# A change to a kernel

A Trainium2 kernel in raw Bass. Each change is traced through the code before it is run; then its result is given, and at the end why.

## The inputs

From the reference program:

~~~python
kernel_name = 'mk_seq_preln_d1_jaxref_r4_7fe4c6'
~~~

The reference program's inputs, by name, type and shape:

~~~text
L0_attn_x: float32 [2, 4096, 256]
L0_attn_ln1_g: float32 [256]
L0_attn_ln1_b: float32 [256]
L0_attn_wq: float32 [256, 256]
L0_attn_wk: float32 [256, 256]
L0_attn_wv: float32 [256, 256]
L0_attn_wo: float32 [256, 256]
L0_attn_ln2_g: float32 [256]
L0_attn_ln2_b: float32 [256]
L0_attn_w1: float32 [256, 1024]
L0_attn_w2: float32 [1024, 256]
L0_ffn_CB: float32 [256, 256]
L0_ffn_SCB: float32 [256]
L0_ffn_bias: float32 [256]
~~~

## The kernel

This version passes the check below. Parts that the changes do not touch are left out, as marked.

~~~python
from contextlib import ExitStack
import concourse.bass as bass
from concourse import mybir
F32 = mybir.dt.float32
F32R = mybir.dt.float32r
I8 = mybir.dt.int8
I32 = mybir.dt.int32
ALU = mybir.AluOpType
ACT = mybir.ActivationFunctionType
AX = mybir.AxisListType
P = 128
D = 256
KT = D // P
FF = 1024
MT = FF // P
HEAD = 16
GH = P // HEAD
CHUNK = 512
TT = CHUNK // P
EPS = 1e-5
STEP = 0.1
KVW = P + 1
NDW = P + GH
SLOTS = 4
def wait(eng, sem, value):
    if isinstance(value, int) and value <= 0:
        return
    eng.wait_ge(sem, value)
def hold(eng, held):
    eng.sem_inc(held, 1)
def build(nc, x, ln1_g, ln1_b, wq, wk, wv, wo, ln2_g, ln2_b, w1, w2, cb, scb, bias, out):
    B, S, _ = x.shape
    CHUNKS = B * S // CHUNK
    PER_SEQ = S // CHUNK
    PAIRS = CHUNKS // 2
    x_v = x.rearrange("b s d -> (b s) d").rearrange("(c p j) d -> c p (j d)", p=P, j=TT)
    out_v = out.rearrange("b s d -> (b s) d").rearrange("(c p j) d -> c p (j d)", p=P, j=TT)
    CE = TT * D
    W1_AT, W2_AT, CB_AT = 0, KT * FF, KT * FF + MT * D
    W2ND = CB_AT + KT * D
    SLICES = PAIRS - 2
    SLICE = W2ND // SLICES
    ctx = ExitStack()
    with ctx:
        def sb(name, shape, dt=F32):
            return ctx.enter_context(nc.sbuf_tensor(name, shape, dt))
        def sem(name):
            return ctx.enter_context(nc.semaphore(name))
        def carve(arena):
            at = [0]
            def take(n):
                at[0] += n
                return arena[:, at[0] - n:at[0]]
            return take
        phi = sb("phi_q", [P, CHUNKS * CE])
        w_hi = sb("w_hi", [P, W2ND], F32R)
        w_lo = sb("w_lo", [P, W2ND], F32R)
# ... lines 58 to 60 left out
        kv = sb("kv_blocks", [P, B * KT * NDW])
        phi_now = sb("phi_q_now", [P, CE])
        ident = sb("ident", [P, P])
        mask = sb("head_mask", [P, P])
# ... lines 65 to 71 left out
        mv1 = [sb(f"mean_var_1{p}", [P, TT * 2]) for p in range(2)]
        mv2 = sb("mean_var_2", [P, TT * 2])
        mv3 = sb("mean_var_3", [P, TT * 2])
        u1 = [sb(f"pow_arg_1{p}", [P, 2 * TT]) for p in range(2)]
        sc1 = [sb(f"scale_shift_1{p}", [P, 4 * TT]) for p in range(2)]
        u2, u3, r2, r3 = (sb(n, [P, TT]) for n in ("pow_arg_2", "pow_arg_3", "rstd_2", "rstd_3"))
        st2 = sb("ln0_scale_shift_now", [P, 2 * TT])
        den = sb("den", [P, 2 * KT * GH])
        rden = sb("rden", [P, 2 * KT * GH])
        table_in, table_out = sb("table_in", [1, 2]), sb("table_out", [1, 2])
        k8 = sb("grid_index", [P, 2, CHUNK], I8)
        h_bias = sb("w1_bias_in_steps", [P, MT])
        f_arena = sb("f32_arena", [P, 6 * CE + 4 * D + SLOTS * (D + KT * KVW) + W2ND])
        r_arena = sb("f32r_arena", [P, 10 * CE], F32R)
        take = carve(f_arena)
        x1 = [take(CE) for _ in range(2)]
        n1 = take(CE)
        a1 = take(CE)
        e_q, relu_q = take(CE), take(CE)
        e_k = [take(D) for _ in range(2)]
        relu_k = [take(D) for _ in range(2)]
        phi_k = [take(D) for _ in range(SLOTS)]
        v_one = [take(KT * KVW) for _ in range(SLOTS)]
        w_raw = take(W2ND)
        take = carve(f_arena)
        x2 = [take(CE) for _ in range(2)]
        take(CE)
        xz, xp, xb, ot = (take(CE) for _ in range(4))
        tf = [take(CHUNK) for _ in range(2)]
        scb_b, bias_b = take(D), take(D)
        take(KT * KVW * SLOTS - 2 * D)
        yb, at_, y2, nt = (take(CE) for _ in range(4))
        take = carve(r_arena)
        n_hi, n_lo = zip(*((take(CE), take(CE)) for _ in range(2)))
        wq_hi, wq_lo = take(KT * D), take(KT * D)
        wkv_hi, wkv_lo = take(KT * 2 * D), take(KT * 2 * D)
        take = carve(r_arena)
        h_hi, h_lo, s_hi, s_lo = (take(CE) for _ in range(4))
        t_hi, t_lo = [take(CHUNK) for _ in range(SLOTS)], [take(CHUNK) for _ in range(SLOTS)]
        s0_hi, s0_lo = take(CE), take(CE)
        def spare(c, n):
            return phi[:, (CHUNKS - 1 - c) * CE:(CHUNKS - 1 - c) * CE + n]
        wq_raw, wkv_raw, wo_raw, cb_raw = spare(3, KT * D), spare(2, KT * 2 * D), spare(1, KT * D), spare(0, KT * D)
        zeros = e_q
        psum = ctx.enter_context(nc.psum_tensor("psum", [P, 8, CHUNK], F32))
        def bank(b):
            return psum[:, b, :]
        TP, QB, PP, KV = 0, 2, 4, 6
        AB, BB, SA, SB2 = 0, 2, 4, 6
        def is_chunk(c, n):
            return isinstance(c, int) and c == n
        def of_chunk(c, usual, first):
            return first if is_chunk(c, 0) else usual
        def within(c):
            return not isinstance(c, int) or c < CHUNKS
        names = """held_pool held_vector kv_zeroed ident_made masks_made half_made cb_turned cb_copied wq_hi_done wkv_hi_done wo_hi_done wq_lo_done
            wkv_lo_done tables_ready w2_half xb_half xp_half bn_half mv_half u_half pow_half n_half turned_half s_hi_half s_lo_half cb_half ot_half out_half
# ... lines 129 to 131 left out
            stats_now y_ready phi_copied num_tile den_plus den_inv attn_tile attn_turned s_hi_a s_lo_a
            o_done y2_ready bn2 mv2_ready u2_ready pow2 n2_ready n2_turned h_bias_turned h_bias_ready h_hi_ready h_lo_ready
            w1_tile grid_ready t_ready t_hi_ready t_lo_v t_lo_p w2_tile xz_ready xp_ready bn3 mv3_ready u3_ready
            pow3 n3_ready n3_turned s_hi_c s_lo_c cb_done ot_ready xb_ready out_ready scb_scaled""".split()
        s = {n: sem(n) for n in names}
        loaded = {n: sem("loaded_" + n) for n in "wq wk wv wo cb w1 w2 ln scb bias".split()}
# ... lines 138 to 140 left out
        def fm(a):
            return a.rearrange("p (k n) -> p k n", k=KT)
        def tm(a):
            return a.rearrange("p (j d) -> p j d", j=TT)
        def splits(it):
            return not isinstance(it, int) or it < SLICES
        def half_tm(a, h):
            return a[:, h * (CE // 2):(h + 1) * (CE // 2)]
        def half_fm(a, h):
            return fm(a)[:, :, h * (CHUNK // 2):(h + 1) * (CHUNK // 2)]
        def chunk(a, c, n=CE):
            return a[:, bass.ds(c * n, n)]
        block = ctx.enter_context(nc.Block())
# ... lines 154 to 169 left out
            def load(c, p):
                sp.dma_start(x2[p], x_v[bass.ds(c, 1)].rearrange("a p n -> (a p) n")).then_inc(x2_loaded[p], 16)
            def store(c):
                sp.wait_ge(s["out_ready"], c + 2)
                sp.dma_start(out_v[bass.ds(c, 1)].rearrange("a p n -> (a p) n"), xb).then_inc(stored, 16)
# ... lines 175 to 198 left out
        def _(g):
# ... lines 200 to 204 left out
            def power1(c, p):
                var = mv1[p][:, 1:2 * TT:2]
                wait(g, s["mv1_ready"], c + 1)
                hold(g, s["held_pool"])
                nc.gpsimd.tensor_scalar(u1[p][:, 0:TT], var, 1.0, EPS, ALU.mult, ALU.add)
                nc.gpsimd.tensor_scalar(u1[p][:, TT:2 * TT], var, 1.0 + EPS, EPS * EPS, ALU.mult, ALU.add).then_inc(s["u1_ready"], 1)
                g.wait_ge(s["u1_ready"], c + 1)
                if p == 0 and isinstance(c, int) and c == 0:
                    g.wait_ge(s["half_made"], 1)
                nc.gpsimd.tensor_tensor(sc1[p][:, 0:2 * TT], u1[p][:, :], minus_half[:, :], ALU.pow).then_inc(s["pow1"], 1)
            def low1(c, p):
                wait(g, s["hi1"], c + 1)
                wait(g, s["q_ready"], c)
                nc.gpsimd.tensor_tensor(n_lo[p], a1, n_hi[p].bitcast(F32), ALU.subtract).then_inc(s["lo1"], 1)
# ... lines 219 to 234 left out
            nc.gpsimd.tensor_tensor(wo_lo[:, :], wo_raw, wo_hi[:, :].bitcast(F32), ALU.subtract).then_inc(s["wo_lo_done"], 1)
            def power(c, u, r, mv, ready, arg, done):
                wait(g, s[ready], c + 1)
                hold(g, s["held_pool"])
                nc.gpsimd.tensor_scalar(u[:, :], mv[:, 1:2 * TT:2], 1.0, EPS, ALU.mult, ALU.add).then_inc(s[arg], 1)
                g.wait_ge(s[arg], c + 1)
                nc.gpsimd.tensor_tensor(r[:, :], u[:, :], minus_half[:, 0:TT], ALU.pow).then_inc(s[done], 1)
            def first_norm(c, p, turn):
                wait(g, s["y_ready"], c)
                hold(g, s["held_pool"])
                nc.gpsimd.tensor_copy(st2[:, :], chunk(stats_all, c, 2 * TT)).then_inc(s["stats_now"], 1)
                g.wait_ge(s["stats_now"], c + 1)
                g.wait_ge(x2_loaded[p], turn * 16 + 16)
                wait(g, s["y2_ready"], c)
                hold(g, s["held_pool"])
                for j in range(TT):
                    i = nc.gpsimd.tensor_scalar(tm(yb)[:, j], tm(x2[p])[:, j], st2[:, j:j + 1], st2[:, TT + j:TT + j + 1],
                                                ALU.mult, ALU.add)
                i.then_inc(s["y_ready"], 1)
            def mlp_low(c, m):
                n = c * (MT // 2) + m // 2
                wait(g, s["t_hi_ready"], c * MT + (m + 1))
                nc.gpsimd.tensor_tensor(t_lo[m % SLOTS], tf[m % 2], t_hi[m % SLOTS].bitcast(F32), ALU.subtract).then_inc(s["t_lo_p"], 1)
            def body(i, p, turn, prv, main, nxt, nn):
                if main:
                    mlp_low(i, 0)
                if prv:
                    power(i - 1, u3, r3, mv3, "mv3_ready", "u3_ready", "pow3")
                if main:
                    wait(g, s["xp_ready"], i)
                    g.wait_ge(s["y2_ready"], i + 1)
                    nc.gpsimd.tensor_tensor(xz, x2[p], y2, ALU.add).then_inc(s["xz_ready"], 1)
                    mlp_low(i, 2)
                if nxt:
                    power(i + 1, u2, r2, mv2, "mv2_ready", "u2_ready", "pow2")
                if main:
                    mlp_low(i, 4)
                if nn:
                    first_norm(i + 2, p, turn + 1)
                if main:
                    mlp_low(i, 6)
                if prv:
                    wait(g, stored, i * 16)
                    nc.gpsimd.tensor_tensor(tm(xb), tm(xp), bias_b.unsqueeze(1).to_broadcast([P, TT, D]),
                                            ALU.add).then_inc(s["xb_ready"], 1)
                if prv:
                    g.wait_ge(s["ot_ready"], i + 2)
                    g.wait_ge(s["xb_ready"], i + 2)
                    nc.gpsimd.tensor_tensor(xb, ot, xb, ALU.add).then_inc(s["out_ready"], 1)
# ... lines 284 to 312 left out
            for h in range(2):
                g.wait_ge(s["mv_half"], h + 1)
                nc.gpsimd.tensor_scalar(u3[:, 2 * h:2 * h + 2], mv3[:, 4 * h + 1:4 * h + 4:2], 1.0, EPS, ALU.mult, ALU.add).then_inc(s["u_half"], 1)
                g.wait_ge(s["u_half"], h + 1)
                nc.gpsimd.tensor_tensor(r3[:, 2 * h:2 * h + 2], u3[:, 2 * h:2 * h + 2], minus_half[:, 0:2], ALU.pow).then_inc(s["pow_half"], 1)
            g.wait_ge(stored, CHUNKS * 16)
            for h in range(2):
                nc.gpsimd.tensor_tensor(half_tm(xb, h).rearrange("p (j d) -> p j d", j=TT // 2),
                                        half_tm(xp, h).rearrange("p (j d) -> p j d", j=TT // 2),
                                        bias_b.unsqueeze(1).to_broadcast([P, TT // 2, D]), ALU.add).then_inc(s["xb_half"], 1)
        @block.scalar
        def _(a):
            act = nc.scalar.activation
            a.dma_start(wkv_raw.rearrange("p (k n) -> p k n", k=KT)[:, :, 0:D], wk.rearrange("(k p) n -> p k n", p=P)).then_inc(loaded["wk"], 16)
            a.dma_start(wkv_raw.rearrange("p (k n) -> p k n", k=KT)[:, :, D:2 * D], wv.rearrange("(k p) n -> p k n", p=P)).then_inc(loaded["wv"], 16)
            with nc.allow_non_contiguous_dma(reason="256 gains and biases, once"):
                for n, v in enumerate((ln1_g, ln1_b, ln2_g, ln2_b)):
                    a.dma_start(lnp[:, n * KT:(n + 1) * KT], v.rearrange("(k p) -> p k", p=P)).then_inc(loaded["ln"], 16)
# ... lines 331 to 342 left out
            a.wait_ge(loaded["ln"], 4 * 16)
            def gain(c, ready, src_bank, dst, row, done):
                wait(a, s[ready], c + 1)
                for k in range(KT):
                    i = act(fm(dst)[:, k], bank(src_bank + k), ACT.Identity,
                            scale=lnp[:, 2 * row * KT + k:2 * row * KT + k + 1],
                            bias=lnp[:, (2 * row + 1) * KT + k:(2 * row + 1) * KT + k + 1])
                i.then_inc(s[done], 1)
            def gain1(c):
                wait(a, s["hi1"], c)
                wait(a, s["lo1"], c)
                gain(c, "n1_turned", TP, a1, 0, "a1_ready")
# ... lines 355 to 362 left out
            def k_tile(c, j):
                t = c * TT + j
                pb = bank(PP + j % 2)
                a.wait_ge(s["kv_tile"], t + 1)
                a.wait_ge(s["phi_k_done"], t + (SLOTS - 1))
                act(e_k[j % 2], pb[:, 0:D], ACT.Exp)
                act(relu_k[j % 2], pb[:, 0:D], ACT.Relu).then_inc(s["exp_k"], 1)
                a.wait_ge(s["kv_done"], t + 1)
                act(v_one[j].rearrange("p (k n) -> p k n", k=KT)[:, :, 0:P],
                    pb[:, D:2 * D].rearrange("p (k n) -> p k n", k=KT), ACT.Copy).then_inc(s["kv_tile_read"], 1)
            def q_chunk(c):
                a.wait_ge(s["q_ready"], c + 2)
                wait(a, s["phi_q_ready"], c + 1)
                act(e_q, psum[:, QB:QB + KT, :].rearrange("p k n -> p (k n)"), ACT.Exp)
                act(relu_q, psum[:, QB:QB + KT, :].rearrange("p k n -> p (k n)"), ACT.Relu).then_inc(s["q_exp"], 1)
            def copy_phi(c):
                wait(a, s["num_tile"], c * TT)
                act(phi_now[:, :], chunk(phi, c), ACT.Copy).then_inc(s["phi_copied"], 1)
            def high(c, turned, b, done):
                b = of_chunk(c, b, AB)
                dst = s0_hi if done == "s_hi_a" and is_chunk(c, 0) else s_hi
                a.wait_ge(s[turned], c + 1)
                for k in range(KT):
                    act(fm(dst)[:, k], bank(b + k), ACT.Copy).then_inc(s[done], 1)
            def high_h(c):
                b = of_chunk(c, SB2, AB)
                a.wait_ge(s["n2_turned"], c + 1)
                wait(a, s["w1_tile"], c * MT)
                for k in range(KT):
                    act(fm(h_hi)[:, k], bank(b + k), ACT.Copy,
                        scale=lnp[:, 2 * KT + k:2 * KT + k + 1]).then_inc(s["h_hi_ready"], 1)
            def pair(it):
                if splits(it):
                    act(w_hi[:, bass.ds(it * SLICE, SLICE)], w_raw[:, bass.ds(it * SLICE, SLICE)], ACT.Copy).then_inc(s["w_hi_done"], 1)
                for p in range(2):
# ... lines 398 to 408 left out
                    if is_chunk(c, CHUNKS - 3):
                        high(0, "attn_turned", SB2, "s_hi_a")
                    if is_chunk(c, CHUNKS - 1):
                        high_h(0)
# ... lines 413 to 419 left out
            a.wait_ge(s["h_bias_ready"], 1)
            def quantise(c, m):
                a.wait_ge(s["w1_tile"], c * MT + (m + 1))
                act(k8[:, m % 2], bank(AB + m % 2), ACT.Identity, scale=1.0 / STEP,
                    bias=h_bias[:, m:m + 1]).then_inc(s["grid_ready"], 1)
            def gelu(c, m):
                n = c * MT + m
                a.wait_ge(s["grid_ready"], n + 3)
                wait(a, s["t_lo_p" if m % 2 == 0 else "t_lo_v"], c * (MT // 2) + m // 2)
                act(tf[m % 2], k8[:, m % 2], ACT.Gelu_apprx_tanh, scale=STEP)
                a.wait_ge(s["w2_tile"], n + 1)
                act(t_hi[m % SLOTS], k8[:, m % 2], ACT.Gelu_apprx_tanh, scale=STEP).then_inc(s["t_hi_ready"], 1)
            def mlp(c, m):
                quantise(c, m)
                gelu(c, m)
            def body(i, prv, main, nxt, nn, o_before_c):
                if main:
                    mlp(i, 0)
                    quantise(i, 1)
                if nxt:
                    wait(a, s["cb_done"], i + 1)
                    high(i + 1, "attn_turned", SB2, "s_hi_a")
                if main:
                    gelu(i, 1)
                    mlp(i, 2)
                    mlp(i, 3)
                if nn:
                    copy_phi(i + 2)
                if main:
                    quantise(i, 4)
                if prv:
                    a.wait_ge(s["o_done"], o_before_c)
                    high(i - 1, "n3_turned", SA, "s_hi_c")
                if main:
                    gelu(i, 4)
                    mlp(i, 5)
                    mlp(i, 6)
                if nxt:
                    high_h(i + 1)
                if main:
                    mlp(i, 7)
            body(0, False, True, True, True, 0)
            with a.Fori(1, CHUNKS - 2) as i:
                body(i, True, True, True, True, i + 2)
            body(CHUNKS - 2, True, True, True, False, CHUNKS)
            body(CHUNKS - 1, True, True, False, False, CHUNKS)
            a.wait_ge(s["cb_done"], CHUNKS + 1)
            for h in range(2):
                a.wait_ge(s["turned_half"], h + 1)
                act(half_fm(s_hi, h), bank(SA + h).rearrange("p (k n) -> p k n", k=KT), ACT.Copy).then_inc(s["s_hi_half"], 1)
        @block.vector
        def _(v):
            ve = nc.vector
            ve.memset(table_in[:, :], 0.0).then_inc(s["tables_ready"], 1)
            ve.memset(zeros[:, 0:KT * KVW], 0.0).then_inc(s["kv_zeroed"], 1)
            for t in v_one:
                i = ve.memset(t.rearrange("p (k n) -> p k n", k=KT)[:, :, P:KVW], 1.0)
            i.then_inc(s["ones_made"], 1)
            v.sem_inc(s["phi_k_done"], SLOTS)
            v.sem_inc(s["ot_ready"], 2)
            v.sem_inc(s["phi_q_ready"], 1)
            def stats(c, src, scratch, mv, first, done):
                sums(src, scratch, first)
                mean_var(c, scratch, mv, first, done)
            def sums(src, scratch, first):
                for j in range(TT):
                    i = ve.bn_stats(scratch[:, 6 * j:6 * j + 6], tm(src)[:, j])
                i.then_inc(s[first], 1)
            def mean_var(c, scratch, mv, first, done):
                v.wait_ge(s[first], c + 1)
                hold(v, s["held_vector"])
                for j in range(TT):
                    i = ve.bn_aggr(mv[:, 2 * j:2 * j + 2], scratch[:, 6 * j:6 * j + 6])
                i.then_inc(s[done], 1)
            def stats1(c, p, turn):
                v.wait_ge(x1_loaded[p], 16 * (turn + 1))
                stats(c, x1[p], bn, mv1[p], "bn1", "mv1_ready")
            def norm1(c, p):
# ... lines 498 to 507 left out
                for j in range(TT):
                    i = ve.tensor_scalar(tm(n1)[:, j], tm(x1[p])[:, j], sc1[p][:, TT + j:TT + j + 1],
                                         sc1[p][:, 3 * TT + j:3 * TT + j + 1], ALU.mult, ALU.add)
                i.then_inc(s["n1_ready"], 1)
            def high1(c, p):
                v.wait_ge(s["a1_ready"], c + 1)
                wait(v, s["q_ready"], c)
                ve.tensor_copy(n_hi[p], a1).then_inc(s["hi1"], 1)
            def phi_key(c, j):
                t = c * TT + j
                v.wait_ge(s["exp_k"], t + 1)
                v.wait_ge(s["kv_done"], t + 1)
                ve.scalar_tensor_tensor(out=phi_k[j], in0=e_k[j % 2], scalar=1.0, in1=relu_k[j % 2],
                                        op0=ALU.min, op1=ALU.add).then_inc(s["phi_k_done"], 1)
            def phi_query(c):
                v.wait_ge(s["q_exp"], c + 2)
                ve.scalar_tensor_tensor(out=chunk(phi, c), in0=e_q, scalar=1.0, in1=relu_q,
                                        op0=ALU.min, op1=ALU.add).then_inc(s["phi_q_ready"], 1)
            def flag_column(first, n, col):
                ve.tensor_reduce(flag_cols[:, col:col + 1], flag_cols[:, first:first + n], AX.X, ALU.max).then_inc(s["flag_max"], 1)
            def flag_value(b, turns, done):
                v.wait_ge(s["flag_turned"], turns)
                ve.tensor_reduce(flags[0:1, turns - 1:turns], psum[0:1, b, 0:P], AX.X, ALU.max).then_inc(s[done], 1)
            stats1(0, 0, 0)
            v.wait_ge(s["wq_hi_done"], 1)
# ... lines 533 to 548 left out
            def finalize(seq):
                v.wait_ge(s["kv_done"], SLOTS + (seq + 1) * PER_SEQ * TT)
                src = bank(KV + seq)[:, 0:KT * KVW].rearrange("p (k n) -> p k n", k=KT)
                blocks = kv[:, seq * KT * NDW:(seq + 1) * KT * NDW].rearrange("p (k n) -> p k n", k=KT)
                ve.tensor_tensor(blocks[:, :, 0:P], src[:, :, 0:P], mask[:, :].unsqueeze(1).to_broadcast([P, KT, P]), ALU.mult)
                for k in range(KT):
                    i = ve.tensor_scalar(blocks[:, k, P:NDW], mask8[:, :], src[:, k, P:KVW], None, ALU.mult)
                i.then_inc(s["kv_ready"], 1)
            def attend(c, half):
                n = c * 2 + half
                b = of_chunk(c, SA, AB)
                src = [bank(b + r)[:, 0:KT * NDW].rearrange("p (k n) -> p k n", k=KT) for r in range(2)]
                dens = psum[:, b:b + 2, 0:KT * NDW].rearrange("p b (k n) -> p b k n", k=KT)[:, :, :, P:NDW]
                v.wait_ge(s["num_tile"], n * 2 + 2)
                ve.tensor_scalar(den[:, :].rearrange("p (b k h) -> p b k h", b=2, k=KT), dens, 1e-6, None,
                                 ALU.add).then_inc(s["den_plus"], 1)
                v.wait_ge(s["den_plus"], n + 1)
                ve.reciprocal(rden[:, :], den[:, :]).then_inc(s["den_inv"], 1)
                v.wait_ge(s["den_inv"], n + 1)
                wait(v, s["attn_turned"], c)
                for r in range(2):
                    ve.tensor_tensor(tm(at_)[:, 2 * half + r].rearrange("p (k h e) -> p k h e", k=KT, h=GH),
                                     src[r][:, :, 0:P].rearrange("p k (h e) -> p k h e", h=GH),
                                     rden[:, r * 2 * GH:(r + 1) * 2 * GH].rearrange("p (k h) -> p k h", k=KT)
                                     .unsqueeze(3).to_broadcast([P, KT, GH, HEAD]),
                                     ALU.mult).then_inc(s["attn_tile"], 1)
            def normalise(c, src, mv, r, powered, done):
                v.wait_ge(s[powered], c + 1)
                for j in range(TT):
                    i = ve.tensor_scalar(tm(nt)[:, j], tm(src)[:, j], mv[:, 2 * j:2 * j + 1], r[:, j:j + 1],
                                         ALU.subtract, ALU.mult)
                i.then_inc(s[done], 1)
            def two(b):
                return psum[:, b:b + 2, :].rearrange("p k n -> p (k n)")
            def mlp_low(c, m):
                v.wait_ge(s["t_hi_ready"], c * MT + (m + 1))
                ve.tensor_tensor(t_lo[m % SLOTS], tf[m % 2], t_hi[m % SLOTS].bitcast(F32), ALU.subtract).then_inc(s["t_lo_v"], 1)
            def low(c, b, ready, done):
                hi_, lo_ = (s0_hi, s0_lo) if done == "s_lo_a" and is_chunk(c, 0) else (s_hi, s_lo)
                for k in range(KT):
                    v.wait_ge(s[ready], c * KT + (k + 1))
                    ve.tensor_tensor(fm(lo_)[:, k], bank(b + k), fm(hi_)[:, k].bitcast(F32), ALU.subtract).then_inc(s[done], 1)
            def attn_low(c):
                low(c, of_chunk(c, SB2, AB), "s_hi_a", "s_lo_a")
            def first_residual(c):
                v.wait_ge(s["o_done"], c + 1)
                v.wait_ge(s["y_ready"], c + 1)
                wait(v, s["xz_ready"], c)
                ve.tensor_tensor(y2, two(of_chunk(c, SB2, AB)), yb, ALU.add).then_inc(s["y2_ready"], 1)
                v.wait_ge(s["y2_ready"], c + 1)
                stats(c, y2, bn, mv2, "bn2", "mv2_ready")
            def norm2(c):
                v.wait_ge(s["mv2_ready"], c + 1)
                normalise(c, y2, mv2, r2, "pow2", "n2_ready")
            def low_h(c):
                b = of_chunk(c, SB2, AB)
                for k in range(KT):
                    v.wait_ge(s["h_hi_ready"], c * KT + (k + 1))
                    ve.scalar_tensor_tensor(out=fm(h_lo)[:, k], in0=bank(b + k), scalar=lnp[:, 2 * KT + k:2 * KT + k + 1],
                                            in1=fm(h_hi)[:, k].bitcast(F32), op0=ALU.mult,
                                            op1=ALU.subtract).then_inc(s["h_lo_ready"], 1)
            def body(i, prv, main, nxt, nn):
                if prv:
                    c = i - 1
                    v.wait_ge(s["w2_tile"], c * MT + (MT + SLOTS))
                    v.wait_ge(s["xz_ready"], c + 1)
                    v.wait_ge(s["xb_ready"], i + 1)
                    ve.tensor_tensor(xp, two(BB), xz, ALU.add).then_inc(s["xp_ready"], 1)
                    v.wait_ge(s["xp_ready"], c + 1)
                    sums(xp, bn_b, "bn3")
                if nxt:
                    attn_low(i + 1)
                if prv:
                    mean_var(i - 1, bn_b, mv3, "bn3", "mv3_ready")
                if main:
                    mlp_low(i, 1)
                if prv:
                    v.wait_ge(s["mv3_ready"], i)
                    normalise(i - 1, xp, mv3, r3, "pow3", "n3_ready")
                if main:
                    mlp_low(i, 3)
                if nxt:
                    first_residual(i + 1)
                if prv:
                    low(i - 1, SA, "s_hi_c", "s_lo_c")
                if nxt:
                    norm2(i + 1)
                if prv:
                    v.wait_ge(s["cb_done"], i + 2)
                    wait(v, s["out_ready"], i)
                    ve.tensor_tensor(tm(ot), two(SA).rearrange("p (j d) -> p j d", j=TT),
                                     scb_b.unsqueeze(1).to_broadcast([P, TT, D]), ALU.mult).then_inc(s["ot_ready"], 1)
                if main:
                    mlp_low(i, 5)
                if nxt:
                    low_h(i + 1)
                if nn:
                    attend(i + 2, 0)
                if main:
                    mlp_low(i, 7)
                if nn:
                    attend(i + 2, 1)
            def pair(it):
                for p in range(2):
                    c = it * 2 + p
                    phi_key(c, 0)
                    if is_chunk(c, CHUNKS - 1):
                        norm2(0)
                    if within(c + 1):
                        high1(c + 1, 1 - p)
                    phi_key(c, 1)
                    if p == 0 and splits(it):
                        cols = bass.ds(it * SLICE, SLICE)
                        v.wait_ge(s["w_hi_done"], it + 1)
                        ve.tensor_tensor(w_lo[:, cols], w_raw[:, cols], w_hi[:, cols].bitcast(F32),
                                         ALU.subtract).then_inc(s["w_lo_done"], 1)
                    phi_key(c, 2)
                    phi_key(c, 3)
                    if is_chunk(c, CHUNKS - 4):
                        attend(0, 0)
                    if within(c + 2):
                        norm1(c + 2, p)
                    if is_chunk(c, CHUNKS - 4):
                        attend(0, 1)
                        phi_query(c)
                    if within(c + 3):
                        stats1(c + 3, 1 - p, it + (1 + p))
                    if p == 1 and splits(it):
                        v.wait_ge(s["w_lo_done"], it + 1)
                        ve.tensor_reduce(flag_cols[:, bass.ds(it + 2, 1)], w_lo[:, bass.ds(it * SLICE, SLICE)].bitcast(F32),
# ... lines 679 to 684 left out
                    if is_chunk(c, CHUNKS - 1):
                        low_h(0)
                        attend(1, 0)
                        attend(1, 1)
                        finalize(1)
                    if not is_chunk(c, CHUNKS - 4):
                        phi_query(c)
            after_seq0 = PER_SEQ // 2 + 1
# ... lines 693 to 710 left out
            for h in range(2):
                v.wait_ge(s["w2_half"], h + 1)
                ve.tensor_tensor(half_tm(xp, h), bank(BB + h), half_tm(xz, h), ALU.add).then_inc(s["xp_half"], 1)
                v.wait_ge(s["xp_half"], h + 1)
                for j in (2 * h, 2 * h + 1):
                    i = ve.bn_stats(bn_b[:, 6 * j:6 * j + 6], tm(xp)[:, j])
                i.then_inc(s["bn_half"], 1)
                v.wait_ge(s["bn_half"], h + 1)
                for j in (2 * h, 2 * h + 1):
                    i = ve.bn_aggr(mv3[:, 2 * j:2 * j + 2], bn_b[:, 6 * j:6 * j + 6])
                i.then_inc(s["mv_half"], 1)
            for h in range(2):
                v.wait_ge(s["pow_half"], h + 1)
                for j in (2 * h, 2 * h + 1):
                    i = ve.tensor_scalar(tm(nt)[:, j], tm(xp)[:, j], mv3[:, 2 * j:2 * j + 1], r3[:, j:j + 1],
                                         ALU.subtract, ALU.mult)
                i.then_inc(s["n_half"], 1)
# ... lines 728 to 732 left out
            for h in range(2):
                v.wait_ge(s["cb_half"], h + 1)
                ve.tensor_tensor(half_tm(ot, h).rearrange("p (j d) -> p j d", j=TT // 2),
                                 bank(AB + h).rearrange("p (j d) -> p j d", j=TT // 2),
                                 scb_b.unsqueeze(1).to_broadcast([P, TT // 2, D]), ALU.mult).then_inc(s["ot_half"], 1)
                v.wait_ge(s["ot_half"], h + 1)
# ... lines 739 to 741 left out
        def _(pe):
            def mm(out_, lhs, rhs, start, stop=True):
                return nc.tensor.matmul(out_, lhs, rhs, start=start, stop=stop, skip_group_check=True)
            def keep_warm(b, n):
                for _ in range(n):
                    mm(bank(b)[:, 0:P], ident[:, :], ident[:, :], start=True)
            def products(out_, terms, start):
                for n, (lhs, rhs) in enumerate(terms):
                    i = mm(out_, lhs, rhs, start=(start and n == 0), stop=(n == len(terms) - 1))
                return i
            def turn(src, b, done):
                for k in range(KT):
                    for j in range(TT):
                        i = nc.tensor.transpose(bank(b + k)[:, j * P:(j + 1) * P], tm(src)[:, j, k * P:(k + 1) * P], ident[:, :])
                i.then_inc(s[done], 1)
            def turn1(c):
                pe.wait_ge(s["n1_ready"], c + 1)
                wait(pe, s["a1_ready"], c)
                if is_chunk(c, CHUNKS - 2):
                    pe.wait_ge(s["attn_tile"], TT)
                if is_chunk(c, CHUNKS - 1):
                    pe.wait_ge(s["s_lo_a"], KT)
                turn(n1, TP, "n1_turned")
            wqh, wql, wkvh, wkvl = (fm(w) for w in (wq_hi, wq_lo, wkv_hi, wkv_lo))
            woh, wol = fm(wo_hi[:, :]), fm(wo_lo[:, :])
# ... lines 767 to 782 left out
            def phase1(exact):
                def kv_tile(c, p, j):
# ... lines 785 to 794 left out
                    for k in range(KT):
                        part = slice(D, 2 * D) if exact else slice(0, 2 * D)
                        mm(o[:, part], h[:, k], wkvl[:, k, part], start=False, stop=False)
                    for k in range(KT):
                        i = mm(o, l[:, k], wkvh[:, k], start=False, stop=(k == KT - 1))
                    i.then_inc(s["kv_tile"], 1)
                def gather(c, seq, j):
                    t = c * TT + j
                    pe.wait_ge(s["phi_k_done"], t + (1 + SLOTS))
                    pe.wait_ge(s["kv_tile_read"], t + 3)
                    for k in range(KT):
                        i = mm(bank(KV + seq)[:, k * KVW:(k + 1) * KVW], phi_k[j][:, k * P:(k + 1) * P],
                               v_one[j][:, k * KVW:(k + 1) * KVW], start=False)
                    i.then_inc(s["kv_done"], 1)
                def query(c, p):
                    wait(pe, s["q_exp"], c + 1)
                    for m in range(KT):
                        cols = slice(m * P, (m + 1) * P)
                        terms = []
                        for k in range(KT):
                            h, l = fm(n_hi[p])[:, k], fm(n_lo[p])[:, k]
                            terms += [(wqh[:, k, cols], h), (wqh[:, k, cols], l)]
                            if not exact:
                                terms.append((wql[:, k, cols], h))
                        i = products(bank(QB + m), terms, True)
                    i.then_inc(s["q_ready"], 1)
                def pair(it, seq):
                    for p in range(2):
# ... lines 823 to 831 left out
                        if is_chunk(c, CHUNKS - 4):
                            pe.wait_ge(s["a1_ready"], c + 2)
                            pe.wait_ge(s["kv_ready"], 1)
                            attention(0, 0, 0)
                        if is_chunk(c, CHUNKS - 3):
                            pe.wait_ge(s["a1_ready"], c + 2)
# ... lines 838 to 842 left out
                        if is_chunk(c, CHUNKS - 1):
                            turn2(0)
                        query(c, p)
                        if is_chunk(c, CHUNKS - 1):
                            pe.wait_ge(s["kv_tile_read"], CHUNKS * TT + 2)
                            attention(1, 0, 0)
                        gather(c, seq, 2)
                        gather(c, seq, 3)
                        if is_chunk(c, CHUNKS - 4):
                            attention(0, 0, 1)
                            pe.wait_ge(s["flag_max"], 2)
                            turn_flag(3 + SLICES, KV)
                        if is_chunk(c, CHUNKS - 1):
                            attention(1, 0, 1)
                for seq in range(B):
                    first, end = seq * PER_SEQ // 2, (seq + 1) * PER_SEQ // 2
                    with pe.Fori(first, end - 2 if seq == B - 1 else end) as it:
                        pair(it, seq)
                pair(PAIRS - 2, B - 1)
                pair(PAIRS - 1, B - 1)
            def attention(c, seq, half):
                b = of_chunk(c, SA, AB)
                if half == 0:
                    pe.wait_ge(s["phi_copied"], c + 1)
                    wait(pe, s["ot_ready"], c)
                for r in range(2):
                    j = 2 * half + r
                    if half == 1:
                        pe.wait_ge(s["attn_tile"], c * TT + (r + 1))
                    for k in range(KT):
                        cols = slice((seq * KT + k) * NDW, (seq * KT + k + 1) * NDW)
                        i = mm(bank(b + r)[:, k * NDW:(k + 1) * NDW], fm(phi_now[:, :])[:, k, j * P:(j + 1) * P], kv[:, cols], start=True)
                    i.then_inc(s["num_tile"], 1)
            def turn_attention(c):
                pe.wait_ge(s["attn_tile"], c * TT + TT)
                if is_chunk(c, 1):
                    pe.wait_ge(s["kv_ready"], B)
                wait(pe, s["h_lo_ready"], c * KT)
                turn(at_, of_chunk(c, SB2, AB), "attn_turned")
            def rows(b, hi, lo, wh, wl, narrow):
                for j in range(TT):
                    terms = []
                    for k in range(KT):
                        h, l = fm(hi)[:, k, j * P:(j + 1) * P], fm(lo)[:, k, j * P:(j + 1) * P]
                        terms += [(h, wh[:, k]), (l, wh[:, k])]
                        if narrow:
                            terms.append((h, wl[:, k]))
                    i = products(bank(b + j // 2)[:, (j % 2) * D:(j % 2 + 1) * D], terms, True)
                return i
            def attention_out(c):
                pe.wait_ge(s["s_hi_a"], c * KT + KT)
                pe.wait_ge(s["s_lo_a"], c * KT + KT)
                rows(of_chunk(c, SB2, AB), of_chunk(c, s_hi, s0_hi), of_chunk(c, s_lo, s0_lo), woh, wol, True).then_inc(s["o_done"], 1)
            def turn2(c):
                pe.wait_ge(s["n2_ready"], c + 1)
                pe.wait_ge(s["y2_ready"], c + 1)
                turn(nt, of_chunk(c, SB2, AB), "n2_turned")
            def phase2(exact):
                def weight_terms(hi, lo, wh, wl):
                    terms = [(hi, wh), (lo, wh)]
                    return terms if exact else terms + [(hi, wl)]
                def up(c, m):
                    if m == 0:
                        pe.wait_ge(s["h_hi_ready"], c * KT + KT)
                        pe.wait_ge(s["h_lo_ready"], c * KT + KT)
                    pe.wait_ge(s["grid_ready"], c * MT + (m + 1))
                    cols = slice(m * P, (m + 1) * P)
                    terms = []
                    for k in range(KT):
                        h, l = fm(h_hi)[:, k], fm(h_lo)[:, k]
                        terms += [(w1h[:, k, cols], h), (w1h[:, k, cols], l)]
                        if not exact:
                            terms.append((w1l[:, k, cols], h))
                    products(bank(AB + m % 2), terms, True).then_inc(s["w1_tile"], 1)
                def down(c, m):
                    if m == 0:
                        wait(pe, s["xp_ready"], c)
                    pe.wait_ge(s["t_hi_ready"], c * MT + (m + 1))
                    pe.wait_ge(s["t_lo_p" if m % 2 == 0 else "t_lo_v"], c * (MT // 2) + (m // 2 + 1))
                    for j in range(TT):
                        h, l = (t[m % SLOTS][:, j * P:(j + 1) * P] for t in (t_hi, t_lo))
                        i = products(bank(BB + j // 2)[:, (j % 2) * D:(j % 2 + 1) * D],
                                     weight_terms(h, l, w2h[:, m], w2l[:, m]), m == 0 and j % 2 == 0)
                        if is_chunk(c, CHUNKS - 1) and m == MT - 1 and j % 2 == 1:
                            i.then_inc(s["w2_half"], 1)
                    if not (is_chunk(c, CHUNKS - 1) and m == MT - 1):
                        i.then_inc(s["w2_tile"], 1)
                def body(i, prv, main, nxt, attend_seq, attended):
                    if main:
                        up(i, 0)
                        up(i, 1)
                    if nxt:
                        turn_attention(i + 1)
                    if main:
                        up(i, 2)
                        up(i, 3)
                        down(i, 0)
                    if nxt:
                        attention_out(i + 1)
                    if main:
                        down(i, 1)
                        up(i, 4)
                    if prv:
                        pe.wait_ge(s["n3_ready"], i)
                        pe.wait_ge(s["attn_tile"], attended)
                        turn(nt, SA, "n3_turned")
                    if main:
                        down(i, 2)
                        up(i, 5)
                        down(i, 3)
                        up(i, 6)
                    if prv:
                        pe.wait_ge(s["s_hi_c"], i * KT)
                        pe.wait_ge(s["s_lo_c"], i * KT)
                        rows(SA, s_hi, s_lo, cbh, cbl, not exact).then_inc(s["cb_done"], 1)
                    if nxt and prv:
                        turn2(i + 1)
                        up(i, 7)
                        down(i, 4)
                        if attend_seq is not None:
                            attention(i + 2, attend_seq, 0)
                    elif nxt:
                        attention(i + 2, attend_seq, 0)
                        up(i, 7)
                        turn2(i + 1)
                        down(i, 4)
                    else:
                        up(i, 7)
                        down(i, 4)
                    down(i, 5)
                    down(i, 6)
                    if attend_seq is not None:
                        attention(i + 2, attend_seq, 1)
                    down(i, 7)
                body(0, False, True, True, 0, 0)
                with pe.Fori(1, PER_SEQ - 2) as i:
                    body(i, True, True, True, 0, i * TT + 2 * TT)
                with pe.Fori(PER_SEQ - 2, CHUNKS - 2) as i:
                    body(i, True, True, True, 1, i * TT + 2 * TT)
                body(CHUNKS - 2, True, True, True, None, CHUNKS * TT)
                body(CHUNKS - 1, True, True, False, None, CHUNKS * TT)
                keep_warm(SB2, 16)
                pe.wait_ge(s["ot_ready"], CHUNKS + 1)
                for h in range(2):
                    pe.wait_ge(s["n_half"], h + 1)
                    for k in range(KT):
                        for r in range(2):
                            i = nc.tensor.transpose(bank(SA + h)[:, k * D + r * P:k * D + (r + 1) * P],
                                                    tm(nt)[:, 2 * h + r, k * P:(k + 1) * P], ident[:, :])
                    i.then_inc(s["turned_half"], 1)
                pe.wait_ge(s["grid_ready"], CHUNKS * MT + 2)
                for h in range(2):
                    pe.wait_ge(s["s_lo_half"], h + 1)
                    for r in range(2):
                        terms = []
                        for k in range(KT):
                            hi, lo = (half_fm(a, h)[:, k, r * P:(r + 1) * P] for a in (s_hi, s_lo))
                            terms += weight_terms(hi, lo, cbh[:, k], cbl[:, k])
                        i = products(bank(AB + h)[:, r * D:(r + 1) * D], terms, True)
                    i.then_inc(s["cb_half"], 1)
            pe.wait_ge(s["kv_zeroed"], 1)
            for b in range(B):
                mm(bank(KV + b)[:, 0:KT * KVW], zeros[:, 0:P], zeros[:, 0:KT * KVW], start=True)
            def turn_flag(col, b):
                nc.tensor.transpose(bank(b)[0:1, 0:P], flag_cols[:, col:col + 1], ident[:, :]).then_inc(s["flag_turned"], 1)
            pe.wait_ge(s["flag_max"], 1)
            turn_flag(2 + SLICES, QB)
            def project_bias():
                pe.wait_ge(loaded["ln"], 4 * 16)
                pe.wait_ge(loaded["w1"], 16)
                w1 = w_raw[:, W1_AT:W2_AT].rearrange("p (k n) -> p k n", k=KT)
                for m in range(MT):
                    i = products(bank(PP + 1)[:, m:m + 1],
                                 [(w1[:, k, m * P:(m + 1) * P], lnp[:, 3 * KT + k:3 * KT + k + 1]) for k in range(KT)], True)
                i.then_inc(s["h_bias_turned"], 1)
# ... lines 1018 to 1033 left out
_INS = ['L0_attn_x', 'L0_attn_ln1_g', 'L0_attn_ln1_b', 'L0_attn_wq', 'L0_attn_wk', 'L0_attn_wv', 'L0_attn_wo',
        'L0_attn_ln2_g', 'L0_attn_ln2_b', 'L0_attn_w1', 'L0_attn_w2', 'L0_ffn_CB', 'L0_ffn_SCB', 'L0_ffn_bias']
def kernel(**inputs):
# ... lines 1037 to 1042 left out
    for name in _INS:
        a = _np.ascontiguousarray(inputs[name])
        arrays[f"in_{name}_dram"] = a
        args.append(nc.dram_tensor(f"in_{name}_dram", a.shape, _mybir.dt.from_np(a.dtype), kind="ExternalInput").ap())
    shape = inputs['L0_attn_x'].shape
    args.append(nc.dram_tensor("out_0_dram", shape, _mybir.dt.float32, kind="ExternalOutput").ap())
# ... lines 1049 to 1052 left out
~~~

## The check

Each version is built for the chip and then run in the instruction-level simulator with its race detector on. The run must end, and the outputs must be finite and agree with the reference within bounds. A version can fail by a data race, a semaphore race, a deadlock, NaN or inf, wrong values, a read of memory that it has not written, or a refusal by the build. The simulator fills memory that was never written with NaN and refuses most reads of bytes that still belong to an earlier tile.

## Change 1, to the kernel above

~~~diff
--- before.py
+++ after.py
@@ -95,7 +95,7 @@
         w_raw = take(W2ND)
         take = carve(f_arena)
         x2 = [take(CE) for _ in range(2)]
-        take(CE)
+        n2t = take(CE)
         xz, xp, xb, ot = (take(CE) for _ in range(4))
         tf = [take(CHUNK) for _ in range(2)]
         scb_b, bias_b = take(D), take(D)
@@ -446,18 +446,19 @@
                 if nn:
                     copy_phi(i + 2)
                 if main:
-                    quantise(i, 4)
+                    mlp(i, 4)
+                    quantise(i, 5)
                 if prv:
                     a.wait_ge(s["o_done"], o_before_c)
                     high(i - 1, "n3_turned", SA, "s_hi_c")
                 if main:
-                    gelu(i, 4)
-                    mlp(i, 5)
+                    gelu(i, 5)
                     mlp(i, 6)
+                    quantise(i, 7)
                 if nxt:
                     high_h(i + 1)
                 if main:
-                    mlp(i, 7)
+                    gelu(i, 7)
             body(0, False, True, True, True, 0)
             with a.Fori(1, CHUNKS - 2) as i:
                 body(i, True, True, True, True, i + 2)
@@ -572,10 +573,10 @@
                                      rden[:, r * 2 * GH:(r + 1) * 2 * GH].rearrange("p (k h) -> p k h", k=KT)
                                      .unsqueeze(3).to_broadcast([P, KT, GH, HEAD]),
                                      ALU.mult).then_inc(s["attn_tile"], 1)
-            def normalise(c, src, mv, r, powered, done):
+            def normalise(c, src, dst, mv, r, powered, done):
                 v.wait_ge(s[powered], c + 1)
                 for j in range(TT):
-                    i = ve.tensor_scalar(tm(nt)[:, j], tm(src)[:, j], mv[:, 2 * j:2 * j + 1], r[:, j:j + 1],
+                    i = ve.tensor_scalar(tm(dst)[:, j], tm(src)[:, j], mv[:, 2 * j:2 * j + 1], r[:, j:j + 1],
                                          ALU.subtract, ALU.mult)
                 i.then_inc(s[done], 1)
             def two(b):
@@ -599,7 +600,7 @@
                 stats(c, y2, bn, mv2, "bn2", "mv2_ready")
             def norm2(c):
                 v.wait_ge(s["mv2_ready"], c + 1)
-                normalise(c, y2, mv2, r2, "pow2", "n2_ready")
+                normalise(c, y2, n2t, mv2, r2, "pow2", "n2_ready")
             def low_h(c):
                 b = of_chunk(c, SB2, AB)
                 for k in range(KT):
@@ -624,26 +625,25 @@
                     mlp_low(i, 1)
                 if prv:
                     v.wait_ge(s["mv3_ready"], i)
-                    normalise(i - 1, xp, mv3, r3, "pow3", "n3_ready")
+                    normalise(i - 1, xp, nt, mv3, r3, "pow3", "n3_ready")
                 if main:
                     mlp_low(i, 3)
                 if nxt:
                     first_residual(i + 1)
+                    norm2(i + 1)
                 if prv:
                     low(i - 1, SA, "s_hi_c", "s_lo_c")
-                if nxt:
-                    norm2(i + 1)
+                if main:
+                    mlp_low(i, 5)
                 if prv:
                     v.wait_ge(s["cb_done"], i + 2)
                     wait(v, s["out_ready"], i)
                     ve.tensor_tensor(tm(ot), two(SA).rearrange("p (j d) -> p j d", j=TT),
                                      scb_b.unsqueeze(1).to_broadcast([P, TT, D]), ALU.mult).then_inc(s["ot_ready"], 1)
-                if main:
-                    mlp_low(i, 5)
+                if nn:
+                    attend(i + 2, 0)
                 if nxt:
                     low_h(i + 1)
-                if nn:
-                    attend(i + 2, 0)
                 if main:
                     mlp_low(i, 7)
                 if nn:
@@ -896,7 +896,7 @@
             def turn2(c):
                 pe.wait_ge(s["n2_ready"], c + 1)
                 pe.wait_ge(s["y2_ready"], c + 1)
-                turn(nt, of_chunk(c, SB2, AB), "n2_turned")
+                turn(n2t, of_chunk(c, SB2, AB), "n2_turned")
             def phase2(exact):
                 def weight_terms(hi, lo, wh, wl):
                     terms = [(hi, wh), (lo, wh)]
@@ -942,33 +942,25 @@
                     if main:
                         down(i, 1)
                         up(i, 4)
+                        down(i, 2)
+                        up(i, 5)
                     if prv:
                         pe.wait_ge(s["n3_ready"], i)
                         pe.wait_ge(s["attn_tile"], attended)
                         turn(nt, SA, "n3_turned")
                     if main:
-                        down(i, 2)
-                        up(i, 5)
                         down(i, 3)
                         up(i, 6)
+                        down(i, 4)
                     if prv:
                         pe.wait_ge(s["s_hi_c"], i * KT)
                         pe.wait_ge(s["s_lo_c"], i * KT)
                         rows(SA, s_hi, s_lo, cbh, cbl, not exact).then_inc(s["cb_done"], 1)
-                    if nxt and prv:
+                    up(i, 7)
+                    if attend_seq is not None:
+                        attention(i + 2, attend_seq, 0)
+                    if nxt:
                         turn2(i + 1)
-                        up(i, 7)
-                        down(i, 4)
-                        if attend_seq is not None:
-                            attention(i + 2, attend_seq, 0)
-                    elif nxt:
-                        attention(i + 2, attend_seq, 0)
-                        up(i, 7)
-                        turn2(i + 1)
-                        down(i, 4)
-                    else:
-                        up(i, 7)
-                        down(i, 4)
                     down(i, 5)
                     down(i, 6)
                     if attend_seq is not None:
~~~

### Trace

1. The hunks, in order.
 - `n2t = take(CE)` names the third CE of the phase 2 arena. Nothing moves and no space is added.
 - Scalar `body`: `mlp(i, 4)` and `quantise(i, 5)` now precede `high(i - 1, ...)`, and `quantise(i, 7)` precedes `high_h(i + 1)`.
 - `normalise` gains `dst`. `norm2` writes `n2t`; chunk i-1's norm keeps `nt`.
 - Vector `body`: `norm2` follows `first_residual`, `mlp_low(i, 5)` precedes the `ot` product, and `attend(i + 2, 0)` precedes `low_h`.
 - `turn2` reads `n2t`.
 - PE `body`: `down(i, 2)`, `up(i, 5)` precede the `nt` turn, `down(i, 4)` precedes the `cb` rows, and `up(i, 7)`, attention half 0, `turn2` come in one common order.

2. What bytes are `n2t`? CE is 4*256 = 1024 and the offset is 2*CE. In phase 1 the takes are x1[0], x1[1], `n1`, so `n2t` is exactly `n1`. Its first write is `norm2(0)`, in the vector `pair` at c = CHUNKS-1. The last `n1` reader is `turn1(CHUNKS-1)` on PE. Vector has by then run `high1(CHUNKS-1)`, whose `v.wait_ge(s["a1_ready"], c + 1)` follows scalar's `gain1` wait for `n1_turned` = CHUNKS. The read is therefore over. `norm1` of a later chunk is shut out by `within(c + 2)`. This reuse is ordered.

3. Is `n2t` written before it is read, and safe to rewrite? `turn2(c)` waits `n2_ready` c+1, posted by `normalise(..., n2t, ...)`. The next write is `norm2(i+1)`, after `first_residual(i+1)` has waited `o_done` i+2. PE posts that in `attention_out(i+1)` of body i, while `turn2(i)` was in body i-1 (phase 1 for i = 0). The Trainium skill's TensorE page says matmuls start and complete in program order, and a transpose is a matmul, so the increment covers the older reads.

4. `nt` now has one steady writer. Chunk i-1's norm in body i follows `w2_tile` >= (i-1)*8+12, the last `down` of body i-1, issued after that body's `turn(nt, SA, ...)`. At i = 1 there is no older `nt` turn. The half tail follows `w2_half`, after the last turn. Ordered.

5. Offsets. The final wait `CHUNKS * MT + 2` puts `grid_ready` at a seed of 2; `w2_tile` has a seed of SLOTS = 4. So `up(m)` waits for quantise m-2, and `gelu(m)` waits for down m-4.
 Scalar order is now Q0 G0 Q1, high(i+1), G1 Q2 G2 Q3 G3, copy, Q4 G4 Q5, high(i-1), G5 Q6 G6 Q7, high_h, G7.
 `k8` has two halves. Q5 writes half 1 after G3, Q6 half 0 after G4, and Q7 half 1 after G5. Each gelu waits n+3, its own quantise. ScalarE is strict FIFO. No half is overwritten early, and the `AB` banks stay guarded by `grid_ready` and `w1_tile`.

6. Can scalar stall before the moved `high(i - 1)`? G4 needs down 0, and `t_lo_p` i*4+2, which pool posts in `mlp_low(i, 2)` before `power(i + 1, ...)`. Q5 needs up 5; PE reaches it through attention_out(i+1), down 1, up 4, down 2. Down 2 needs G2 and pool's low 2; up 5 needs Q3. None waits on `n3_turned` or on the later `high`. No cycle.

7. PE up to the `cb` rows, a middle trip i = 5. `turn(nt)` waits `n3_ready` 5 and `attn_tile` 28, chunk 6 complete from body 4. Down 3 needs vector low 3, ahead of `first_residual(6)`. Up 6 needs Q4.
 Does the earlier down 4 close a loop? It needs G4, before `high`, and pool low 4 (`t_lo_p` 23). Pool first runs `power(6, ...)`, needing `mv2_ready` 7 from vector's `first_residual(6)`. That needs `o_done` 7, already issued, and `xz_ready` 6, done by pool before low 2. Nothing there needs `cb_done`. The rows then need `s_hi_c` and `s_lo_c` of 10. Vector posts the latter after `norm2(6)`, whose `pow2` comes from that same pool power step. The chain opens.

8. Vector low 5 now stands before `ot`. G5 follows `high(i - 1)` and needs down 1 and an older `t_lo_v`, not `ot_ready`. Low 5 proceeds, then `cb_done` 7 arrives, since PE needs only down 4 before the rows. Pool's output sum waits for `ot_ready` at its body end; vector's `out_ready` 5 comes from the previous body.

9. The common PE tail: up 7 needs Q5. `attention(7, ..., 0)` needs `phi_copied` 8, from scalar before Q4, and `ot_ready` 7, that is the seed 2 plus products 0 to 4, the last being body 5's. Vector posts it before `attend(7, 0)`. SA banks 4 and 5 are free exactly then. `turn2(6)` needs `n2_ready` and `y2_ready`, both earlier on vector. Q7 needs up 7; `high_h(6)` waits `w1_tile` 48 and `n2_turned` 7. G6 before it needs down 2 and pool low 4. Vector `low_h` follows `attend(7, 0)`, which does not depend on `high_h`. G7 needs down 3 and low 5, both past. Down 6 needs pool low 6 behind `first_norm(7)`, whose `y2_ready` 7 is met. Attention half 1 waits for `attn_tile` from `attend(7, 0)`, already ahead. It moves to the end.

10. Is `h_hi` or `h_lo` overwritten under up 7? `high_h` waits for all eight ups, and `low_h` waits `h_hi_ready`. SB2 banks 6 and 7: `turn2` waits for `y2_ready`, and the next `turn_attention` for `h_lo_ready`. `s_lo` is rewritten by `low(i - 1)` after `first_residual` has seen `o_done`. `yb` is rewritten after `y2_ready`. `t_hi`, `t_lo` slots rest on `w2_tile`, and `tf` on the `t_lo` waits. All hold in the new order.

11. First trip, body(0): no `prv`. PE runs down 4, up 7, `attention(2, 0, 0)` with `ot_ready` 2 seeded, then `turn2(1)`. SA was drained, because `turn_attention(1)` waited `attn_tile` 8. Body CHUNKS-2: `attend_seq` is None, so up 7 goes straight to `turn2(CHUNKS-1)`. Body CHUNKS-1: `nxt` is false, `high_h` is absent, and `if nxt` skips `turn2`; `w2_half` still hangs on m = 7 alone. The tail's SA transposes wait `ot_ready` CHUNKS+1.

12. Accumulation: each BB bank starts only at m = 0, j even, and downs keep the order 0 to 7. No moved product writes BB. `n2t` is F32 SBUF like `nt`, legal for both engines. `normalise` calls in left-out vector lines and the `pair` gaps cannot be checked; the printed callers all carry `dst`.

13. Weighing: the riskiest new access is `norm2(0)` writing the bytes of `n1`, closed by `v.wait_ge(s["a1_ready"], c + 1)` in `high1(CHUNKS-1)`; for later chunks `v.wait_ge(s["o_done"], c + 1)` closes it. No cycle or unordered pair was found, so the version is expected to pass.

Verdict before the run: it passes the check (chance of passing: 91 in 100).

### Result

The version passed the check. It also gave the right result on a Trainium2 chip.

## Why change 1 passed

A near version failed with a data race:

~~~text
RaceCondition: Single-core race (core 0)
WRITE(f32_arena) without proper synchronization with prior op READ(f32_arena) which is PE instruction #1099, but this WRITE is only synchronized with PE instructions through #1074.
Prior Instruction I-3785 :  PE Matmult wait:S[attn_tile]>=R[PE_tmp_3782] out=[dt.float32@psum_set+2048:[[4096, 128], [1, 128]]] in=[dt.float32@ident_set:[[128, 128], [1, 128]], dt.float32@f32_arena_set+12296:[[13832, 128], [1, 128]]] start_tensor_calc=True stop_tensor_calc=True is_transpose=True tile_size=(128, 128) tile_position=(0, 0) 
[cut]
~~~

From that version to this one:

~~~diff
--- before.py
+++ after.py
@@ -96,5 +96,5 @@
         take = carve(f_arena)
         x2 = [take(CE) for _ in range(2)]
-        take(CE)
+        n2t = take(CE)
         xz, xp, xb, ot = (take(CE) for _ in range(4))
         tf = [take(CHUNK) for _ in range(2)]
@@ -574,8 +574,8 @@
                                      .unsqueeze(3).to_broadcast([P, KT, GH, HEAD]),
                                      ALU.mult).then_inc(s["attn_tile"], 1)
-            def normalise(c, src, mv, r, powered, done):
+            def normalise(c, src, dst, mv, r, powered, done):
                 v.wait_ge(s[powered], c + 1)
                 for j in range(TT):
-                    i = ve.tensor_scalar(tm(nt)[:, j], tm(src)[:, j], mv[:, 2 * j:2 * j + 1], r[:, j:j + 1],
+                    i = ve.tensor_scalar(tm(dst)[:, j], tm(src)[:, j], mv[:, 2 * j:2 * j + 1], r[:, j:j + 1],
                                          ALU.subtract, ALU.mult)
                 i.then_inc(s[done], 1)
@@ -601,5 +601,5 @@
             def norm2(c):
                 v.wait_ge(s["mv2_ready"], c + 1)
-                normalise(c, y2, mv2, r2, "pow2", "n2_ready")
+                normalise(c, y2, n2t, mv2, r2, "pow2", "n2_ready")
             def low_h(c):
                 b = of_chunk(c, SB2, AB)
@@ -626,5 +626,5 @@
                 if prv:
                     v.wait_ge(s["mv3_ready"], i)
-                    normalise(i - 1, xp, mv3, r3, "pow3", "n3_ready")
+                    normalise(i - 1, xp, nt, mv3, r3, "pow3", "n3_ready")
                 if main:
                     mlp_low(i, 3)
@@ -897,5 +897,5 @@
                 pe.wait_ge(s["n2_ready"], c + 1)
                 pe.wait_ge(s["y2_ready"], c + 1)
-                turn(nt, of_chunk(c, SB2, AB), "n2_turned")
+                turn(n2t, of_chunk(c, SB2, AB), "n2_turned")
             def phase2(exact):
                 def weight_terms(hi, lo, wh, wl):
~~~

The change moves `norm2(i + 1)` ahead of `low(i - 1, SA, "s_hi_c", "s_lo_c")`. That `low` waits for `s_hi_c`, which scalar's `high` posts only after `n3_turned`. In the passing kernel this chain kept the chunk i+1 norm from overwriting `nt` while PE still turned chunk i-1's norm from it. Once moved, `norm2` has behind it only waits such as `o_done`, and PE issues `attention_out(i + 1)` before `turn(nt, SA, "n3_turned")`.

The near version kept one buffer and raced. Its message fits: the prior read waits on `attn_tile`, writes psum+2048 (bank 4, `SA`) and reads `f32_arena_set+12296`. The second set of takes puts `nt` at 2048 + 1024 + 4096 + 1024 + 512 + 520 + 3072 = 12296. The message does not print the write; it is likely the moved `norm2`.

`n2t = take(CE)`, with `norm2` and `turn2` both using it, removes the pair. In the bodies `nt` is then rewritten only after the `w2_tile` wait, which covers the turn because PE matmuls complete in order, as the Trainium skill's TensorE page states. `n2t` itself is rewritten after `o_done`, which covers `turn2` of the previous body. The deciding rule, that a write needs proper synchronization with the earlier read, is in the message.

The trace in hindsight. The forecast was right. Steps 3 and 4 decided it: each buffer has one steady writer, behind `o_done` for `n2t` and behind `w2_tile` for `nt`. Step 2 closed the overlap with `n1`, and steps 6 to 9 closed the new order against deadlock. One sentence of step 12 is false: it says that no moved product writes BB, but the moved `down(i, 2)` and `down(i, 4)` both write BB banks. The accumulation stays right for the other reason that step 12 gives, that the downs keep the order 0 to 7 and each bank starts only at m = 0. The trace did not say what the old shared `nt` would have done after the move, though its facts rule that race out. Seed values for `grid_ready` and `w2_tile`, and all seeds in left-out lines, were inferred; the pass agrees with them. Step 12's doubt about left-out `normalise` callers is settled, since the version built and ran. The right result on the chip also stands.

To carry over. When a buffer's writer moves earlier on one engine, check which wait between the old and new places covered another engine's read of that buffer. If the buffer is split instead, check the wait before each rewrite of both halves and the bytes the new name reuses.
